# A change to a kernel

A Trainium2 kernel in raw Bass. Each change is traced through the code before it is run; then its result is given, and at the end why.

## The inputs

From the reference program:

~~~python
kernel_name = 'mk_flamingo_gated_d2_seqx_r8_b06e83'
~~~

The reference program's inputs, by name, type and shape:

~~~text
x: float32 [8, 256, 128]
ctx_1024: float32 [8, 512, 128]
g_xattn: float32 [2]
g_ffn: float32 [2]
L0_xattn_Wq: float32 [128, 128]
L0_xattn_bq: float32 [128]
L0_xattn_Wk: float32 [128, 128]
L0_xattn_bk: float32 [128]
L0_xattn_Wv: float32 [128, 128]
L0_xattn_bv: float32 [128]
L0_xattn_Wo: float32 [128, 128]
L0_xattn_bo: float32 [128]
L0_ffn_gate_w: float32 [8, 128]
L0_ffn_gate_b: float32 [8]
L0_ffn_w1: float32 [8, 512, 128]
L0_ffn_b1: float32 [8, 512]
L0_ffn_w2: float32 [8, 128, 512]
L0_ffn_b2: float32 [8, 128]
L1_xattn_sa_wq: float32 [128, 128]
L1_xattn_sa_bq: float32 [128]
L1_xattn_sa_wk: float32 [128, 128]
L1_xattn_sa_bk: float32 [128]
L1_xattn_sa_wv: float32 [128, 128]
L1_xattn_sa_bv: float32 [128]
L1_xattn_ln1_g: float32 [128]
L1_xattn_ln1_b: float32 [128]
L1_xattn_ca_wq: float32 [128, 128]
L1_xattn_ca_bq: float32 [128]
L1_xattn_ca_wk: float32 [128, 128]
L1_xattn_ca_bk: float32 [128]
L1_xattn_ca_wv: float32 [128, 128]
L1_xattn_ca_bv: float32 [128]
L1_xattn_ln2_g: float32 [128]
L1_xattn_ln2_b: float32 [128]
L1_xattn_fc1_w: float32 [128, 512]
L1_xattn_fc1_b: float32 [512]
L1_xattn_fc2_w: float32 [512, 128]
L1_xattn_fc2_b: float32 [128]
L1_xattn_ln3_g: float32 [128]
L1_xattn_ln3_b: float32 [128]
L1_ffn_g1: float32 [128]
L1_ffn_g2: float32 [128]
L1_ffn_wq: float32 [128, 128]
L1_ffn_wk: float32 [128, 32]
L1_ffn_wv: float32 [128, 32]
L1_ffn_wo: float32 [128, 128]
L1_ffn_gate: float32 [128, 4]
L1_ffn_w1: float32 [4, 128, 384]
L1_ffn_w2: float32 [4, 384, 128]
L1_ffn_w3: float32 [4, 128, 384]
~~~

## The kernel

This version passes the check below. Parts that the changes do not touch are left out, as marked.

~~~python
from contextlib import ExitStack
import numpy as np
import concourse.bass as bass
import concourse.mybir as mybir
from concourse.alu_op_type import AluOpType as ALU
F32 = mybir.dt.float32
BF16 = mybir.dt.bfloat16
ACT = mybir.ActivationFunctionType
AX = mybir.AxisListType
P = 128
D = 128
B = 8
SQ = 256
QT = SQ // P
SC = 512
HEADS = 16
HD = D // HEADS
PARTS = 3
ROWS = PARTS * PARTS * HD
MROW = 96
KROWS = MROW + PARTS
GH = 4
NG = HEADS // GH
VW = 32
# ... lines 25 to 30 stand in the diff
E1, H1 = 4, 384
HF = 512
BLK = 512
NBLK = B * SQ // BLK
BT = BLK // P
EPS = 1e-5
EPS_RMS = 1.1920928955078125e-07
class Lin:
    def __init__(self, k, m=0):
        self.k, self.m = k, m
    def __add__(self, o):
        return Lin(self.k + o.k, self.m + o.m) if isinstance(o, Lin) else Lin(self.k + o, self.m)
    def __sub__(self, o):
        return self + (-o)
    def __mul__(self, c):
        return Lin(self.k * c, self.m * c)
    def half(self):
        return Lin(self.k // 2, self.m // 2)
    def odd(self):
        return self.k % 2
    def on(self, j):
        return self.k if j is None or self.m == 0 else j * self.m + self.k
class Att:
    def __init__(self, n, name, keys, own_kv, rope, wo, tail):
        self.n, self.name, self.keys, self.own_kv, self.rope, self.wo, self.tail = n, name, keys, own_kv, rope, wo, tail
# ... lines 56 to 58 left out
        self.gs = self.slots // NG
        self.lead = 2 * self.gs + self.gs // 2
ATTS = [
    Att(0, "att0", SC, False, False, True, "gate"),
    Att(1, "att1", SQ, True, False, False, "affine"),
    Att(2, "att2", SC, False, False, False, "affine"),
    Att(3, "att3", SQ, True, True, True, "rms"),
# ... lines 66 to 72 stand in the diff
    def number(steps, iters):
        uses = sum(s[3] for s in steps)
        out = []
        for kind, b, arg, use in steps:
            out.append((kind, b, arg, Lin(count[0], uses if iters else 0) if use else None))
            count[0] += use
        if iters:
            count[0] += uses * (iters - 1)
        segs.append((iters, out))
    def s_units(b, s, out, u):
        out.append(("S", b, (s, u), 0))
        if u == 1 and s % gs == gs - 1:
            out.append(("maxsplit", b, s // gs, 0))
    def project(b):
        return [("q", b, None, 1), ("k", b, None, 1)]
    def output(b):
        it = {6: [("ctx", b, 0, 1)], 7: [("ctx", b, 1, 1)], 15: [("nT", b, None, 1)]}
        if a.wo:
            it[8] = [("aT", b, None, 1)]
            it[11] = [("proj", b, None, 1)]
            it[14] = [("apply", b, None, 0)]
        else:
            it[8] = [("resid", b, None, 0)]
            it[12] = [("apply", b, None, 0)]
        return it
    def body(b, first, left):
        items = {p: [] for p in range(16)}
        def put(p, *steps):
            items[p] += list(steps)
        put(M0, ("maxT", b, 1, 1))
        if left >= 1:
            put(LQ, ("loadqk", b + 1, None, 0))
        if not first:
            put(LR, ("loadres", b - 1, None, 0))
        put(M0 + 4, ("maxT", b, 2, 1))
        put(M0 + 8, ("maxT", b, 3, 1))
        if left >= 1:
            put(M0 + 12, ("maxT", b + 1, 0, 1))
        if left >= 2:
            put(2, ("q", b + 2, None, 1), ("qsplit", b + 2, None, 0))
            put(4, ("k", b + 2, None, 1), ("ksplit", b + 2, 0, 0))
            put(5, ("qstore", b + 2, None, 0))
            if a.kt > 2:
                put(9, ("ksplit", b + 2, 1, 0))
            put(10 if a.kt == 2 else 14, ("kstore", b + 2, None, 0))
# ... lines 118 to 124 stand in the diff
            put(LI, ("loadin", b + 3, None, 0))
        out = []
        for s in range(sl):
            out.append(("E", b, s, 0))
# ... lines 129 to 134 left out
            out += items[per * s]
            if s >= gs or not first:
                out.append(("AV", b if s >= gs else b - 1, ((s // gs - 1) % NG, s % gs), 0))
# ... lines 138 to 142 left out
    pre = [("loadin", Lin(b), None, 0) for b in range(2)]
    for b in range(2):
        pre += project(Lin(b)) + [("qsplit", Lin(b), None, 0), ("ksplit", Lin(b), 0, 0)]
        if a.kt > 2:
            pre.append(("ksplit", Lin(b), 1, 0))
        pre += [("qstore", Lin(b), None, 0), ("kstore", Lin(b), None, 0)]
        if b == 0:
            pre += [("loadqk", Lin(0), None, 0), ("v", Lin(0), None, 1), ("loadin", Lin(2), None, 0)]
            for s in range(a.lead):
                for u in range(2):
                    s_units(Lin(0), s, pre, u)
    pre.append(("maxT", Lin(0), 0, 1))
    number(pre, None)
    number(body(Lin(0), True, 7), None)
    iters = (B - 4) // 2
    number(body(Lin(1, 2), False, 3) + body(Lin(2, 2), False, 3), iters)
# ... lines 159 to 170 stand in the diff
        def sb(name, shape, dt=F32):
            return es.enter_context(nc.sbuf_tensor(name, shape, dt))
        def sem(name):
            return es.enter_context(nc.semaphore(name))
        def scratch(name, shape, dt=F32):
            return nc.dram_tensor(name, shape, dt, kind="Internal").ap()
        T = B * SQ
        feat = {n: scratch(f"feat_{n}", (P, T)) for n in ("att0", "moe0", "att1", "att2", "ffn", "att3", "moe1")}
# ... lines 179 to 182 left out
        RES = {"att0": ("x", "x1"), "att1": ("z", "y1"), "att2": ("y1", "y2"), "att3": ("z4", "u")}
        NEXT = {"att0": "moe0", "att1": "att2", "att2": "ffn", "att3": "moe1"}
# ... lines 185 to 187 left out
        misc = es.enter_context(nc.psum_tensor("misc", [P, 512], F32))
# ... lines 189 to 207 left out
        nhalf = sb("nhalf", [P, BT])
        epss = sb("epss", [P, 2, BT])
        zeros = sb("zeros", [P, QT, GH])
        zero8 = zeros[:, :, :]
# ... lines 212 to 228 left out
        Kst = sb("Kst", [P, 2, HEADS, SC], BF16)
        Qst = sb("Qst", [P, 2, HEADS, SQ], BF16)
        Vx = sb("Vx", [P, 2, SC // P, HEADS, VW])
# ... lines 232 to 246 left out
        att = sb("att", [P, QT, D])
# ... lines 248 to 251 left out
        nT = sb("nT", [P, SQ])
        stats = sb("stats", [P, BT, 6])
# ... lines 254 to 256 left out
        hid = prob[:, 0:4, :].rearrange("p a (b c) -> p (a b) c", b=2)
        gated = prob[:, 4:8, :].rearrange("p a (b c) -> p (a b) c", b=2)
        fin = sb("fin", [P, 2, BLK])
# ... lines 260 to 263 left out
        lg = sb("lg", [P, BT, E0])
        lg2 = sb("lg2", [P, BT, E0])
        lg3 = sb("lg3", [P, BT, E0])
        lg4 = sb("lg4", [P, BT, E0])
        oh1 = sb("oh1", [P, BT, E0])
        mx = sb("mx", [P, BT])
        mn = sb("mn", [P, BT])
        ohb = sb("ohb", [P, BT, E0], BF16)
        ohT = sb("ohT", [E0, BLK], BF16)
        ohTf = sb("ohTf", [E0, BLK])
# ... lines 274 to 280 stand in the diff
        k_stored = [sem("k_stored0"), sem("k_stored1")]
        qk_loaded = [sem("qk_loaded0"), sem("qk_loaded1")]
        rows_landed = [sem("rows_landed0"), sem("rows_landed1")]
        res_loaded = [sem("res_loaded0"), sem("res_loaded1")]
        out_stored = [sem("out_stored0"), sem("out_stored1")]
# ... lines 286 to 295 left out
        q_split = sem("q_split")
        k_split = sem("k_split")
        max_split = sem("max_split")
# ... lines 299 to 304 stand in the diff
        f_norm = sem("f_norm")
        gate_ready = sem("gate_ready")
        exp_in = sem("exp_in")
# ... lines 308 to 312 left out
        gated_used = sem("gated_used")
        y_filled = sem("y_filled")
        y_ready = sem("y_ready")
# ... lines 316 to 322 stand in the diff
        for name in order:
# ... lines 324 to 337 stand in the diff
                ga_at += NBLK * {"norm0": 0, "moe0": E0 * 4, "ffn": 0, "moe1": E1 * 3}[name]
                mask_at += NBLK * {"norm0": 0, "moe0": E0, "ffn": 0, "moe1": E1}[name]
                gate_at += NBLK * {"norm0": 0, "moe0": 1, "ffn": 0, "moe1": 1}[name]
                yb_at += NBLK * (name != "norm0")
# ... lines 342 to 350 stand in the diff
        CONSTS = 16 * 6
        WEIGHTS = 16 * (16 + 11)
        WEIGHTS2 = WEIGHTS + 16 * 5
        STORED0 = [next(p["stored"] for p in plan if p["name"] == a.name) for a in ATTS]
        V_USE = {}
        for ph in plan:
            if "att" in ph:
                for iters, steps in ph["segs"]:
                    for st in steps:
                        if st[0] == "v":
                            V_USE[(ph["name"], st[1].k, st[1].m)] = st[3]
        def v_made(a, b):
            if (a.name, b.k, b.m) in V_USE:
# ... lines 364 to 369 stand in the diff
        def batch_no(a, b):
            return b + B * a.n
        def group_no(a, b, g):
            return (b + B * a.n) * NG + g
# ... lines 374 to 378 left out
        def value(eng, c, j):
            return c.on(j) if j is None or c.m == 0 else eng.snap(c.on(j))
        def run_att(eng, ph, step_fn):
            for iters, steps in ph["segs"]:
                if iters:
                    with eng.Fori(0, iters) as j:
                        for st in steps:
# ... lines 386 to 390 left out
        def _(sp):
# ... lines 392 to 395 left out
            def weight(dst, src):
                sp.dma_start(dst, src).then_inc(weights_loaded, 16)
# ... lines 398 to 404 left out
            count_regs = [sp.alloc_register(f"count{i}") for i in range(2)]
            def early(c, j, i):
                if j is None or c.m == 0:
# ... lines 408 to 420 stand in the diff
                    sp.dma_start(dst[:, par, :, :], rows[src][blk, :].rearrange("(t p) d -> p t d", p=P)) \
                        .then_inc(f_loaded[par], 16)
            def store_block(ph, i):
                name, f, par = ph["name"], FF[ph["name"]], i % 2
                blk = slice(i * BLK, (i + 1) * BLK)
                if f["norm"]:
                    sp.wait_ge(misc_drained, ph["misc"] + tail_misc(ph, i) + 1)
                    nxt = {"norm0": "att0", "moe0": "att1", "ffn": "att3"}[name]
                    sp.dma_start(feat[nxt][:, blk], fT[:, :]).then_inc(out_stored[par], 16)
                else:
                    sp.wait_ge(y_ready, ph["y"] + i + 1)
                    sp.wait_ge(f_norm, 3 * NBLK + i + 1)
                for src, dst in {"norm0": [], "moe0": [(ft1, "x2"), (ft2, "z")], "ffn": [(ft2, "x3"), (ft3, "z4")],
                                 "moe1": [(ft1, "out")]}[name]:
                    sp.dma_start(rows[dst][blk, :].rearrange("(t p) d -> p t d", p=P), src[:, :, :]) \
                        .then_inc(out_stored[par], 16)
            def att_step(a, kind, b, arg, m, j):
                n = batch_no(a, b)
# ... lines 439 to 444 stand in the diff
                    sp.dma_start(inT[:, par, :], src[at]).then_inc(in_loaded[par], 16)
                    if not a.own_kv:
                        sp.dma_start(ctxT[:, par, :], dram["ctxT"][at]).then_inc(in_loaded[par], 16)
                elif kind == "qstore":
                    before = early(n.half() * 96, j, 0)
                    sp.wait_ge(q_split, (n + 1).on(j))
                    if n.m or n.k >= 2:
                        sp.wait_ge(qk_loaded[par], before)
# ... lines 453 to 458 left out
                elif kind == "loadqk":
                    stored_q = early((n.half() + 1) * 16, j, 0)
                    stored_k = early((n.half() + 1) * 32, j, 1)
# ... lines 462 to 467 stand in the diff
                    w = PARTS * HD
                    for r in range(PARTS):
                        sp.dma_start(Qst[w * r:w * r + w, par, :, :], q_src).then_inc(qk_loaded[par], 16)
                    sp.wait_ge(k_stored[par], stored_k)
                    for r in range(PARTS):
                        sp.dma_start(Kst[w * r:w * r + w, par, :, 0:a.keys],
                                     k_src[HD * r:HD * r + w, :, 0:a.keys]).then_inc(qk_loaded[par], 16)
                elif kind == "maxT":
                    sp.wait_ge(misc_drained, (m + 1).on(j))
                    sp.dma_start(Qst[MROW:MROW + PARTS, par, GH * arg:GH * arg + GH, :], mrow[:, arg % 2, :]) \
                        .then_inc(rows_landed[arg % 2], 16)
                elif kind == "loadres":
                    src = rows[RES[a.name][0]].rearrange("(b t p) d -> b p t d", p=P, t=QT)
                    sp.dma_start(res[:, par, :, :], src[b.on(j)]).then_inc(res_loaded[par], 16)
                elif kind == "nT":
                    at = value(sp, b, j)
                    sp.wait_ge(misc_drained, (m + 1).on(j))
                    dst = rows[RES[a.name][1]].rearrange("(b t p) d -> b p t d", p=P, t=QT)
                    own = newres if a.tail != "affine" else normed
                    sp.dma_start(dst[at], own[:, par, :, :]).then_inc(out_stored[par], 16)
# ... lines 488 to 494 stand in the diff
                    load_block(ph, 0)
                    load_block(ph, 1)
                    for n, i in WI.items():
# ... lines 498 to 514 left out
                elif "att" in ph:
# ... lines 516 to 521 left out
                    run_att(sp, ph, att_step)
                else:
                    load_block(ph, 0)
                    load_block(ph, 1)
                    for i in range(NBLK):
                        store_block(ph, i)
                        if i + 2 < NBLK:
                            load_block(ph, i + 2)
            sp.wait_ge(out_stored[0], plan[-1]["stored"] + 16 * NBLK // 2)
# ... lines 531 to 543 stand in the diff
                po.tensor_tensor(r[:, c0:c1], src[:, c0:c1], parts[:, 0, c0:c1], ALU.subtract)
                po.drain()
                po.tensor_copy(parts[:, 1, c0:c1], r[:, c0:c1])
                po.drain()
                return po.tensor_tensor(parts[:, 2, c0:c1], r[:, c0:c1], parts[:, 1, c0:c1], ALU.subtract)
            def att_step(a, kind, b, arg, m, j):
                n = batch_no(a, b)
                if kind == "qsplit":
                    split(qf, qp, rq, 0, SQ, q_ready, (n + 1).on(j), j).then_inc(q_split, 1)
                elif kind == "ksplit":
                    last = split(kf, kp, rk, SQ * arg, SQ * arg + SQ, k_ready, (n + 1).on(j), j)
                    if arg == a.kt // 2 - 1:
                        last.then_inc(k_split, 1)
                elif kind == "maxsplit":
                    g = group_no(a, b, arg)
                    po.drain()
                    po.wait_ge(s_drained, (slot_no(a, b, (arg + 1) * a.gs) * 2).on(j))
                    if g.m or g.k >= 4:
                        po.wait_ge(rows_landed[arg % 2], (g.half() * 16 - 16).on(j))
                    src = nmax[:, arg, :, :]
                    r3 = mres[:, 0, :].rearrange("p (a b) -> p a b", a=QT)
                    r4 = mres[:, 1, :].rearrange("p (a b) -> p a b", a=QT)
                    dst = mparts[:, arg, :, :, :]
                    po.tensor_tensor(dst[:, :, 0, :], src, zero8, ALU.add)
                    po.drain()
                    po.tensor_tensor(r3, src, dst[:, :, 0, :], ALU.subtract)
                    po.drain()
                    po.tensor_copy(dst[:, :, 1, :], r3)
                    po.drain()
                    po.tensor_tensor(dst[:, :, 2, :], r3, dst[:, :, 1, :], ALU.subtract).then_inc(max_split, 1)
                elif kind in ("resid", "proj"):
                    po.drain()
                    po.wait_ge(stats_ready, (n + 1).on(j))
                    rsqrt(QT, 2 if a.tail == "rms" else 1).then_inc(rstd_ready, 1)
            def rsqrt(t, how):
                if how == 2:
                    po.tensor_tensor(rin[:, 0:t], mv[:, 0:t, 0], mv[:, 0:t, 0], ALU.mult)
                    po.drain()
                    po.tensor_tensor(rin[:, 0:t], rin[:, 0:t], mv[:, 0:t, 1], ALU.add)
                    po.drain()
                    po.tensor_tensor(rin[:, 0:t], rin[:, 0:t], epss[:, 1, 0:t], ALU.add)
                else:
                    po.tensor_tensor(rin[:, 0:t], mv[:, 0:t, 1], epss[:, 0, 0:t], ALU.add)
                po.drain()
                return po.tensor_tensor(rstd[:, 0:t], rin[:, 0:t], nhalf[:, 0:t], ALU.pow)
            for ph in plan:
                if "att" in ph:
# ... lines 591 to 602 stand in the diff
            act.activation(tg[:, :], gates[:, :], ACT.Tanh)
            act.activation(maskb[:, :, :], mask_f[:, :, :], ACT.Copy)
            act.activation(sel_b[:, :, :], sel_f[:, :, :], ACT.Copy)
# ... lines 606 to 612 stand in the diff
                if kind == "E":
                    c = slot_no(a, b, arg)
                    act.wait_ge(e_filled, (c + 1).on(j))
                    back = arg - RING
                    if b.m or b.k > 0 or back >= 0:
                        gb = group_no(a, b, 0) + back // a.gs
                        act.wait_ge(av_filled, (gb + 1).on(j))
                    act.activation(prob[:, arg % RING, :], e_ps[:, arg % 2, :], ACT.Exp).then_inc(probs_ready, 1)
                elif kind == "AV" and arg[1] == a.gs - 1:
                    act.wait_ge(av_filled, (group_no(a, b, arg[0]) + 1).on(j))
                    act.activation(OT[:, par, arg[0], :], av_ps[:, 0:SQ], ACT.Copy).then_inc(av_drained, 1)
# ... lines 624 to 643 left out
                elif kind == "maxT":
                    gn = group_no(a, b, arg)
                    act.wait_ge(misc_filled, (m + 1).on(j))
                    if gn.m or gn.k >= 2:
                        act.wait_ge(rows_landed[arg % 2], (gn.half() * 16).on(j))
                    act.activation(mrow[:, arg % 2, :], misc[0:PARTS * GH, :].bitcast(BF16)[:, 0:SQ], ACT.Copy) \
# ... lines 650 to 653 left out
                elif kind == "nT":
                    act.wait_ge(misc_filled, (m + 1).on(j))
                    act.wait_ge(out_stored[1 - par], ((b + 1).half() * 32 + STORED0[a.n]).on(j))
                    act.activation(nT[:, :], misc[:, 0:SQ], ACT.Copy).then_inc(misc_drained, 1)
# ... lines 658 to 664 stand in the diff
                    elif kind == "choose" and name == "moe1":
                        act.wait_ge(exp_in, i + 1)
                        act.activation(lg3[:, :, 0:E1], lg2[:, :, 0:E1], ACT.Exp).then_inc(exp_out, 1)
                    elif kind == "y":
                        act.wait_ge(y_filled, ph["y"] + i + 1)
                        if i:
                            act.wait_ge(misc_filled, ph["misc"] + FF_ORDER[name].index(("back", i - 1)) + 1)
                        bias = cols[:, CI["fc2_b"]:CI["fc2_b"] + 1] if name == "ffn" else 0.0
                        act.activation(ysb[:, :], av_ps[:, :], ACT.Identity, bias=bias).then_inc(y_ready, 1)
                    elif isinstance(kind, tuple) and kind[0] == "h":
                        e, t = kind[1:]
                        c = i * f["hid"] + e * f["tiles"] + t
                        act.wait_ge(hid_filled, ph["hid"] + c + 1)
                        if name == "ffn":
                            if c >= 8:
                                act.wait_ge(gated_used, ph["hid"] + c - 7)
                            act.activation(hid[:, c % 8, :], hid_ps[:, c % 4, :], ACT.Relu,
                                           bias=fc1b[:, t:t + 1]).then_inc(hid_ready, 1)
                        elif name == "moe0":
                            if c >= 8:
                                act.wait_ge(gated_ready, c - 7)
                            act.activation(hid[:, c % 8, :], hid_ps[:, c % 4, :], ACT.Relu,
                                           bias=b1_0[:, e, t:t + 1]).then_inc(hid_ready, 1)
                        else:
                            if c >= 8:
# ... lines 690 to 703 stand in the diff
                for i in range(t):
                    ve.bn_stats(stats[:, i, :], src[:, i, :])
                ve.drain()
                for i in range(t):
                    last = ve.bn_aggr(mv[:, i, :], stats[:, i, :])
# ... lines 709 to 719 left out
            def att_step(a, kind, b, arg, m, j):
# ... lines 721 to 739 left out
                elif kind in ("q", "k") and a.rope:
                    first = 0 if kind == "q" else 2
# ... lines 742 to 744 left out
                    stored, per = (q_stored, 16) if kind == "q" else (k_stored, 32)
                    ve.wait_ge(stored[1 - par], ((n + 1).half() * per).on(j))
# ... lines 747 to 775 left out
                elif kind in ("resid", "proj"):
                    ve.drain()
                    ve.wait_ge(res_loaded[par], ((n.half() + 1) * 16).on(j))
                    ve.wait_ge(out_stored[par], (b.half() * 32 + STORED0[a.n]).on(j))
# ... lines 780 to 789 left out
                            ve.scalar_tensor_tensor(out=new, in0=t3, scalar=tg[:, GI["att0"]:GI["att0"] + 1],
                                                    in1=old, op0=ALU.mult, op1=ALU.add)
# ... lines 792 to 811 left out
            def one_hot(dst, src, e, top):
                bc = [P, BT, e]
                io = iota[:, E0 - e:E0].unsqueeze(1).to_broadcast(bc)
# ... lines 815 to 821 left out
                ve.drain()
                ve.tensor_tensor(dst, mn[:, :].unsqueeze(2).to_broadcast(bc), io, ALU.is_equal)
                ve.drain()
# ... lines 825 to 830 stand in the diff
                    stored = ph["stored"] + 16 * f["stores"] * ((i + 1) // 2)
                    if kind == "norm":
                        ve.wait_ge(f_loaded[par], loaded)
                        stats_of(fres[:, par, :, :], BT).then_inc(f_stats, 1)
                        ve.wait_ge(f_rstd, ph["fstat"] + i + 1)
# ... lines 836 to 838 left out
                    elif kind == "gate":
                        ve.wait_ge(misc_filled, idx + 1)
                        e = f["experts"]
                        src = misc[:, 0:BT * e].rearrange("p (t e) -> p t e", e=e)
                        ve.drain()
                        if name == "moe0":
                            ve.tensor_tensor(lg[:, :, :], src, gb0[:, :].unsqueeze(1).to_broadcast([P, BT, E0]),
                                             ALU.add).then_inc(misc_drained, 1)
                        else:
                            ve.tensor_copy(lg[:, :, 0:E1], src).then_inc(misc_drained, 1)
                    elif kind == "choose":
# ... lines 850 to 854 left out
                        else:
# ... lines 856 to 881 left out
                            ve.tensor_tensor(oh1[:, :, 0:E1], l3, wide(mn), ALU.mult).then_inc(gate_ready, 1)
                    elif kind == "spread":
                        ve.wait_ge(misc_filled, idx + 1)
                        if i:
                            ve.wait_ge(mask_filled, ph["mask"] + i * f["experts"])
# ... lines 887 to 890 left out
                        else:
                            ve.tensor_copy(ohTf[0:E1, :], misc[0:E1, :]).then_inc(misc_drained, 1)
                    elif isinstance(kind, tuple) and kind[0] == "h" and name != "ffn":
                        e, t = kind[1:]
                        c = i * f["hid"] + e * f["tiles"] + t
                        ve.wait_ge(hid_ready, ph["hid"] + c + 1)
                        if c >= 8:
                            ve.wait_ge(gated_used, ph["hid"] + c - 7)
                        mk = i * f["experts"] + e
                        ve.wait_ge(mask_filled, ph["mask"] + mk + 1)
# ... lines 901 to 903 left out
                        else:
                            ve.wait_ge(hid_filled, ph["hid"] + c + 1)
# ... lines 906 to 910 left out
                    elif kind == "back":
                        ve.wait_ge(misc_filled, idx + 1)
                        ve.wait_ge(f_loaded[par], loaded)
                        ve.wait_ge(out_stored[1 - par], stored)
# ... lines 915 to 930 left out
                    elif kind == "tail2":
                        ve.wait_ge(f_rstd, ph["fstat"] + i * f["stats"] + 1)
                        if name == "moe0":
                            if i:
                                ve.wait_ge(misc_filled, ph["misc"] + FF_ORDER[name].index(("nT", i - 1)) + 1)
# ... lines 936 to 944 left out
                            ve.scalar_tensor_tensor(out=ft2[:, :, :], in0=t3, scalar=tg[:, GI["ffn"]:GI["ffn"] + 1],
                                                    in1=fres2[:, par, :, :], op0=ALU.mult, op1=ALU.add)
                            stats_of(ft2, BT).then_inc(f_stats, 1)
                    elif kind == "tail3":
                        ve.wait_ge(f_rstd, ph["fstat"] + i * f["stats"] + 2)
                        apply_norm(ft3, ft2, BT)
                        stats_of(ft3, BT).then_inc(f_stats, 1)
                    elif kind == "tail4":
                        ve.wait_ge(f_rstd, ph["fstat"] + i * f["stats"] + 3)
# ... lines 954 to 957 left out
            for ph in plan:
                if "att" in ph:
                    run_att(ve, ph, att_step)
                else:
                    ff_block(ph)
# ... lines 963 to 969 stand in the diff
            def att_step(a, kind, b, arg, m, j):
                n = batch_no(a, b)
                par = b.odd()
# ... lines 973 to 975 left out
                if kind == "S":
                    s, u = arg
# ... lines 978 to 982 left out
                    if a.kt == 4:
                        last = pe.matmul(s_ps[:, u, :], Qst[0:ROWS, par, s, u * P:u * P + P],
                                         Kst[0:ROWS, par, s, :], start=True, stop=True)
# ... lines 986 to 999 left out
                elif kind == "E":
                    c = slot_no(a, b, arg)
                    if arg % a.gs == 0:
                        g = group_no(a, b, arg // a.gs)
                        pe.wait_ge(rows_landed[(arg // a.gs) % 2], (g.half() * 16 + 16).on(j))
# ... lines 1005 to 1020 left out
                elif kind == "AV":
                    g, t0 = arg
                    gn = group_no(a, b, g)
                    if t0 == 0:
                        pe.wait_ge(probs_ready, (slot_no(a, b, (g + 1) * a.gs)).on(j))
# ... lines 1026 to 1052 left out
                elif kind == "maxT":
                    pe.wait_ge(max_split, (group_no(a, b, arg) + 1).on(j))
# ... lines 1055 to 1058 left out
                elif kind == "ctx":
                    if arg == 0:
                        pe.wait_ge(av_drained, (group_no(a, b, NG - 1) + 1).on(j))
# ... lines 1062 to 1064 left out
                elif kind == "aT":
                    for t in range(QT):
                        last = pe.transpose(misc[:, t * P:t * P + P], att[:, t, :], ident[:, :])
# ... lines 1068 to 1073 left out
                elif kind == "nT":
                    pe.wait_ge(norm_ready, (n + 1).on(j))
                    for t in range(QT):
                        last = pe.transpose(misc[:, t * P:t * P + P], normed[:, par, t, :], ident[:, :])
                    last.then_inc(misc_filled, 1)
            def ff_block(ph):
# ... lines 1080 to 1085 stand in the diff
                    x = fin[:, par, :]
                    if kind == "nT":
                        src = {"norm0": ft3, "moe0": ft2, "ffn": ft1}[name]
                        pe.wait_ge(f_norm, ph["fnorm"] + i + 1)
                        for t in range(BT):
# ... lines 1091 to 1097 stand in the diff
                            last = pe.matmul(misc[:, t * e:t * e + e], x[:, t * P:t * P + P], gw[:, :], start=True,
                                             stop=True)
                        last.then_inc(misc_filled, 1)
                    elif kind == "spread":
                        pe.wait_ge(gate_ready, ph["gate"] + i + 1)
                        for t in range(BT):
                            if name == "moe0":
                                last = pe.transpose(misc[0:E0, :].bitcast(BF16)[:, t * P:t * P + P], ohb[:, t, :],
                                                    identb[:, :])
                            else:
                                last = pe.transpose(misc[0:E1, t * P:t * P + P], oh1[:, t, 0:E1], ident[:, :])
                        last.then_inc(misc_filled, 1)
                    elif kind == "mask0":
                        pe.wait_ge(misc_drained, ph["misc"] + FF_ORDER[name].index(("spread", i)) + 1)
# ... lines 1112 to 1115 left out
                    elif isinstance(kind, tuple) and kind[0] == "mask":
                        e = kind[1]
                        mk = i * f["experts"] + e
                        if mk >= 2:
                            pe.wait_ge(gated_ready, ph["ga"] + (mk - 1) * f["tiles"])
                        if name == "moe0":
                            pe.matmul(s_ps[:, mk % 2, :], sel_b[:, e, :], ohT[:, :], start=True, stop=True) \
                                .then_inc(mask_filled, 1)
                        else:
                            pe.matmul(s_ps[:, mk % 2, :], sel_f[0:E1, e, :], ohTf[0:E1, :], start=True, stop=True) \
                                .then_inc(mask_filled, 1)
                    elif isinstance(kind, tuple) and kind[0] == "h":
                        e, t = kind[1:]
                        c = i * f["hid"] + e * f["tiles"] + t
                        if name == "moe1":
                            if c >= 2:
                                pe.wait_ge(gated_ready, ph["ga"] + c - 1)
                            pe.matmul(hid_ps[:, 2 * (c % 2), :], w1_1[:, e, t * P:t * P + P], x, start=True, stop=True)
                            pe.matmul(hid_ps[:, 2 * (c % 2) + 1, :], w3_1[:, e, t * P:t * P + P], x, start=True,
# ... lines 1135 to 1141 stand in the diff
                                pe.wait_ge(hid_ready, ph["hid"] + c - 3)
                            w = fc1[:, t * P:t * P + P] if name == "ffn" else w1_0[:, e, t * P:t * P + P]
                            pe.matmul(hid_ps[:, c % 4, :], w, x, start=True, stop=True).then_inc(hid_filled, 1)
                    elif isinstance(kind, tuple) and kind[0] == "down":
                        e, t = kind[1:]
                        c = i * f["hid"] + e * f["tiles"] + t
                        if name == "ffn":
                            pe.wait_ge(hid_ready, ph["hid"] + c + 1)
                            w, src = fc2[:, t, :], hid[:, c % 8, :]
                        else:
                            pe.wait_ge(gated_ready, ph["ga"] + c + 1)
                            w = w2_0[:, e, t, :] if name == "moe0" else w2_1[:, e, t, :]
                            src = gated[:, c % 8, :]
                        first = e == 0 and t == 0 and name != "moe0"
                        end = e == f["experts"] - 1 and t == f["tiles"] - 1
                        mm = pe.matmul(av_ps[:, :], w, src, start=first, stop=end)
                        mm.then_inc(gated_used, 1)
                        if end:
                            pe.wait_ge(gated_used, ph["hid"] + c + 1)
# ... lines 1161 to 1166 left out
            for n, ph in enumerate(plan):
                if n == 1:
                    pe.wait_ge(weights_loaded, WEIGHTS)
                if ph["name"] == "ffn":
                    pe.wait_ge(weights_loaded, WEIGHTS2)
                if "att" in ph:
                    run_att(pe, ph, att_step)
                else:
                    ff_block(ph)
def ff_steps(name, experts, tiles, lag):
    out = []
    if name == "norm0":
        for i in range(NBLK):
            out += [("norm", i), ("nT", i)]
        return out
    def tail(i):
        if name == "moe1":
            return [("back", i)]
        if name == "moe0":
            return [("back", i), ("tail2", i), ("nT", i)]
# ... lines 1187 to 1198 stand in the diff
            for p, s in zip(pos, t0):
                extra.setdefault(p, []).append(s)
        if i + 1 < NBLK and name != "ffn":
            pos = {"moe0": [19, 20, 30], "moe1": [5, 6, 10]}[name]
            for p, s in zip(pos, gate(i + 1)):
                extra.setdefault(p, []).append(s)
        for n in range(len(work) + lag):
            if n < len(work):
                e, t = work[n]
                if t == 0 and name != "ffn":
                    out.append((("mask", e), i))
                out.append((("h", e, t), i))
            if n >= lag:
                out.append((("down", *work[n - lag]), i))
            out += extra.get(n, [])
# ... lines 1214 to 1222 stand in the diff
    a = {k: np.asarray(v) for k, v in inputs.items()}
    f32 = np.float32
    c = np.ascontiguousarray
    perm = np.array([h * HD + d for d in range(HD) for h in range(HEADS)])
    kv_of = np.array([(h // 4) * HD + d for d in range(HD) for h in range(HEADS)])
    swap = np.array([h * HD + (d + HD // 2) % HD for d in range(HD) for h in range(HEADS)])
    kv_swap = np.array([(h // 4) * HD + (d + HD // 2) % HD for d in range(HD) for h in range(HEADS)])
    v_of = np.array([(h // 4) * HD + d for h in range(HEADS) for d in range(HD)])
    wts = np.stack([
# ... lines 1232 to 1236 left out
    vecs = np.stack([a["L0_xattn_bo"], a["L0_xattn_bv"], a["L1_xattn_sa_bv"], a["L1_xattn_ca_bv"],
# ... lines 1238 to 1279 left out
~~~

## The check

Each version is built for the chip and then run in the instruction-level simulator with its race detector on. The run must end, and the outputs must be finite and agree with the reference within bounds. A version can fail by a data race, a semaphore race, a deadlock, NaN or inf, wrong values, a read of memory that it has not written, or a refusal by the build. The simulator fills memory that was never written with NaN and refuses most reads of bytes that still belong to an earlier tile.

## Change 1, to the kernel above

~~~diff
--- before.py
+++ after.py
@@ -25,6 +25,7 @@
 SCALE = float(HD) ** -0.5
 RING = 8
 M0 = 1
+TWO_ONES = float(np.array(0x3F803F80, np.uint32).view(np.float32))
 LQ, LR, LI = 1, 4, 12
 BIG = -1.0e30
 E0, H0 = 8, 512
@@ -66,7 +67,7 @@
 ]
 SLOT0 = [sum(a.slots for a in ATTS[:n]) * B for n in range(4)]
 IN0 = [sum((1 if a.own_kv else 2) for a in ATTS[:n]) * 16 * B // 2 for n in range(4)]
-def att_steps(a, misc0):
+def att_steps(a, misc0, split_post):
     gs, sl = a.gs, a.slots
     segs = []
     count = [misc0]
@@ -118,7 +119,6 @@
         if not first:
             for p, st in output(b - 1).items():
                 put(p, *st)
-            put(15, ("store", b - 1, None, 0))
         if left >= 1:
             put(10, ("v", b + 1, None, 1))
         if left >= 3:
@@ -159,12 +159,10 @@
     for b in range(2 * iters + 1, B):
         number(body(Lin(b), False, B - 1 - b), None)
     last = Lin(B - 1)
-    post = [("loadres", last, None, 0)] + [("AV", last, (NG - 1, p), 0) for p in range(gs)]
-    for p, st in sorted(output(last).items()):
-        post += st
-    post.append(("store", last, None, 0))
-    number(post, None)
-    return segs, count[0]
+    post = [st for p, sts in sorted(output(last).items()) for st in sts]
+    tail = [("loadres", last, None, 0)] + [("AV", last, (NG - 1, p), 0) for p in range(gs)]
+    number(tail if split_post else tail + post, None)
+    return segs, post, count[0]
 def program(nc, dram, outs):
     es = ExitStack()
     with es:
@@ -274,7 +272,7 @@
         tmp = sb("tmp", [P, 512])
         const_loaded = sem("const_loaded")
         weights_loaded = sem("weights_loaded")
-        zeroed = sem("zeroed")
+        operands_set = sem("operands_set")
         consts_made = sem("consts_made")
         in_loaded = [sem("in_loaded0"), sem("in_loaded1")]
         q_stored = [sem("q_stored0"), sem("q_stored1")]
@@ -299,6 +297,7 @@
         stats_ready = sem("stats_ready")
         rstd_ready = sem("rstd_ready")
         norm_ready = sem("norm_ready")
+        fin_loaded = [sem("fin_loaded0"), sem("fin_loaded1")]
         f_loaded = [sem("f_loaded0"), sem("f_loaded1")]
         f_stats = sem("f_stats")
         f_rstd = sem("f_rstd")
@@ -316,7 +315,7 @@
         plan = []
         misc_at = 0
         stored_at = 0
-        fstat_at = fnorm_at = fload_at = 0
+        fstat_at = fnorm_at = fload_at = fin_at = 0
         hid_at = mask_at = ga_at = gate_at = yb_at = 0
         order = ["norm0", "att0", "moe0", "att1", "att2", "ffn", "att3", "moe1"]
         atts = {a.name: a for a in ATTS}
@@ -324,14 +323,17 @@
             ph = {"name": name, "misc": misc_at, "stored": stored_at}
             if name in atts:
                 ph["att"] = atts[name]
-                ph["segs"], misc_at = att_steps(atts[name], misc_at)
+                ph["segs"], post, misc_at = att_steps(atts[name], misc_at, name in ("att0", "att2", "att3"))
                 stored_at += 2 * 16 * B // 2
             else:
-                ph.update(fstat=fstat_at, fnorm=fnorm_at, fload=fload_at, hid=hid_at, mask=mask_at,
+                if name != "norm0":
+                    ph["before"], ph["post"] = plan[-1]["att"], post
+                ph.update(fstat=fstat_at, fnorm=fnorm_at, fload=fload_at, fin=fin_at, hid=hid_at, mask=mask_at,
                           ga=ga_at, gate=gate_at, y=yb_at)
-                misc_at += NBLK * {"norm0": 1, "moe0": 4, "ffn": 2, "moe1": 3}[name]
+                misc_at += len(FF_ORDER[name])
                 stored_at += 16 * NBLK // 2 * {"norm0": 1, "moe0": 3, "ffn": 3, "moe1": 1}[name]
-                fload_at += 16 * NBLK // 2 * {"norm0": 1, "moe0": 2, "ffn": 3, "moe1": 3}[name]
+                fload_at += 16 * NBLK // 2 * {"norm0": 1, "moe0": 1, "ffn": 2, "moe1": 2}[name]
+                fin_at += 16 * NBLK // 2 * (name != "norm0")
                 fstat_at += NBLK * {"norm0": 1, "moe0": 1, "ffn": 3, "moe1": 0}[name]
                 fnorm_at += NBLK * {"norm0": 1, "moe0": 1, "ffn": 1, "moe1": 0}[name]
                 hid_at += NBLK * {"norm0": 0, "moe0": E0 * 4, "ffn": 4, "moe1": E1 * 3}[name]
@@ -342,9 +344,9 @@
             plan.append(ph)
         FF = {
             "norm0": dict(misc=1, loads=1, stats=1, norm=1, stores=1),
-            "moe0": dict(misc=4, loads=2, stats=1, norm=1, stores=3, experts=E0, tiles=4, lag=4),
-            "ffn": dict(misc=2, loads=3, stats=3, norm=1, stores=3, experts=1, tiles=4, lag=4),
-            "moe1": dict(misc=3, loads=3, stats=0, norm=0, stores=1, experts=E1, tiles=3, lag=3),
+            "moe0": dict(misc=4, loads=1, stats=1, norm=1, stores=3, experts=E0, tiles=4, lag=4),
+            "ffn": dict(misc=2, loads=2, stats=3, norm=1, stores=3, experts=1, tiles=4, lag=4),
+            "moe1": dict(misc=3, loads=2, stats=0, norm=0, stores=1, experts=E1, tiles=3, lag=3),
         }
         for f in FF.values():
             f["hid"] = f.get("experts", 0) * f.get("tiles", 0)
@@ -364,6 +366,12 @@
                 return V_USE[(a.name, b.k, b.m)] + 1
             base = V_USE[(a.name, 2, 2)]
             return Lin(base.k + (b.k - 2) * (base.m // 2) + 1, base.m if b.m else 0)
+        def post_misc(ph, k):
+            key = (("post", k), 0)
+            return Lin(ph["misc"] + FF_ORDER[ph["name"]].index(key)) if key in FF_ORDER[ph["name"]] else None
+        def post_step(step_fn, ph, k):
+            kind, b, arg, use = ph["post"][k]
+            step_fn(ph["before"], kind, b, arg, post_misc(ph, k), None)
         def tail_misc(ph, i):
             return FF_ORDER[ph["name"]].index(("nT", i))
         block = es.enter_context(nc.Block())
@@ -408,13 +416,15 @@
                     return c.k
                 sp.reg_mov(count_regs[i], c.on(j))
                 return count_regs[i]
+            def load_fin(name, i):
+                sp.dma_start(fin[:, i % 2, :], feat[name][:, i * BLK:(i + 1) * BLK]).then_inc(fin_loaded[i % 2], 16)
             def load_block(ph, i):
                 name, f = ph["name"], FF[ph["name"]]
                 par = i % 2
                 if i >= 2:
                     sp.wait_ge(out_stored[par], ph["stored"] + 16 * f["stores"] * (i // 2))
-                if name != "norm0":
-                    sp.dma_start(fin[:, par, :], feat[name][:, i * BLK:(i + 1) * BLK]).then_inc(f_loaded[par], 16)
+                if name != "norm0" and i >= 2:
+                    load_fin(name, i)
                 blk = slice(i * BLK, (i + 1) * BLK)
                 for dst, src in {"norm0": [(fres, "x")], "moe0": [(fres, "x1")], "ffn": [(fres, "y2"), (fres2, "x2")],
                                  "moe1": [(fres, "u"), (fres2, "x3")]}[name]:
@@ -439,6 +449,11 @@
                 par = b.odd()
                 if kind == "loadin":
                     at = value(sp, b, j)
+                    if a.name == "att2" and b.m == 0 and b.k <= 3:
+                        count = STORED0[1] + 32 * ((b.k // 2 + 1) if b.k < 3 else B // 2)
+                        sp.wait_ge(out_stored[par], count)
+                        if b.k == 3:
+                            sp.wait_ge(out_stored[1 - par], count)
                     if b.m or b.k >= 2:
                         sp.wait_ge(misc_filled, v_made(a, b - 2).on(j))
                     src = feat[a.name].rearrange("p (b c) -> b p c", c=SQ)
@@ -462,6 +477,8 @@
                     if b.m or b.k >= 2:
                         used = value(sp, slot_no(a, b - 1, 0), j)
                         sp.wait_ge(e_filled, used)
+                    if a.n == 0 and b.m == 0 and b.k == 0:
+                        sp.wait_ge(operands_set, 1)
                     sp.wait_ge(q_stored[par], stored_q)
                     q_src = q_scr[par].rearrange("t (d h) c -> (t d) h c", h=HEADS)
                     k_src = k_scr[par].rearrange("t (d h) c -> (t d) h c", h=HEADS)
@@ -488,7 +505,15 @@
                     dst = feat[NEXT[a.name]].rearrange("p (b c) -> b p c", c=SQ)
                     sp.dma_start(dst[at], nT[:, :]).then_inc(out_stored[par], 16)
             for ph in plan:
-                if ph["stored"]:
+                if "post" in ph:
+                    first = STORED0[ph["before"].n]
+                    sp.wait_ge(out_stored[0], first + 64)
+                    sp.wait_ge(out_stored[1], first + 64)
+                    load_fin(ph["name"], 0)
+                    load_fin(ph["name"], 1)
+                    for k, st in enumerate(ph["post"]):
+                        att_step(ph["before"], st[0], st[1], st[2], post_misc(ph, k), None)
+                if ph["stored"] and not (ph["name"] == "att2"):
                     sp.wait_ge(out_stored[0], ph["stored"])
                     sp.wait_ge(out_stored[1], ph["stored"])
                 if ph["name"] == "norm0":
@@ -531,13 +556,15 @@
             sp.wait_ge(out_stored[1], plan[-1]["stored"] + 16 * NBLK // 2)
         @block.gpsimd
         def _(po):
-            for tile, value in ((Kst[64:P, :, :, :], 0.0), (Qst[64:P, :, :, :], 0.0), (nhalf[:, :], -0.5),
-                                (Vx[:, :, :, :, :], 0.0), (epss[:, 0, :], EPS), (epss[:, 1, :], EPS_RMS), (zero8, 0.0)):
-                po.memset(tile, value)
-                po.drain()
-            po.memset(Kst[MROW:P, :, :, :], 1.0)
+            po.memset(nhalf[:, :], -0.5)
+            po.memset(epss[:, 0, :], EPS)
+            po.memset(epss[:, 1, :], EPS_RMS)
+            po.memset(zero8, 0.0)
+            po.memset(Kst[64:P, :, :, :].bitcast(F32), 0.0)
+            po.memset(Qst[64:P, :, :, :].bitcast(F32), 0.0)
             po.drain()
-            po.memset(Vx[:, :, :, :, HD:HD + 1], 1.0).then_inc(zeroed, 1)
+            def ones_rows():
+                po.memset(Kst[MROW:P, :, :, :].bitcast(F32), TWO_ONES).then_inc(operands_set, 1)
             def split(src, parts, r, c0, c1, sem_in, count, j):
                 po.drain()
                 po.wait_ge(sem_in, count)
@@ -591,12 +618,16 @@
                     run_att(po, ph, att_step)
                 else:
                     f = FF[ph["name"]]
+                    for st in ph.get("post", ()):
+                        att_step(ph["before"], st[0], st[1], st[2], None, None)
                     for i in range(NBLK):
                         for s in range(f["stats"]):
                             po.drain()
                             po.wait_ge(f_stats, ph["fstat"] + i * f["stats"] + s + 1)
                             rms = ph["name"] == "ffn" and s == 2
                             rsqrt(BT, 2 if rms else 1).then_inc(f_rstd, 1)
+                    if ph["name"] == "norm0":
+                        ones_rows()
         @block.scalar
         def _(act):
             act.wait_ge(const_loaded, CONSTS)
@@ -606,7 +637,6 @@
             act.activation(identb[:, :], ident[:, :], ACT.Copy)
             act.activation(qbias[:, :], cols[:, :], ACT.Copy, scale=SCALE).then_inc(consts_made, 1)
             act.wait_ge(consts_made, 1)
-            act.wait_ge(weights_loaded, WEIGHTS)
             def att_step(a, kind, b, arg, m, j):
                 n = batch_no(a, b)
                 par = b.odd()
@@ -658,7 +688,9 @@
             def ff_block(ph):
                 name, f = ph["name"], FF[ph["name"]]
                 for kind, i in FF_STEPS[name]:
-                    if kind == "nT":
+                    if kind[0] == "post":
+                        post_step(att_step, ph, kind[1])
+                    elif kind == "nT":
                         act.wait_ge(misc_filled, ph["misc"] + FF_ORDER[name].index((kind, i)) + 1)
                         act.wait_ge(out_stored[1 - i % 2], ph["stored"] + 16 * f["stores"] * ((i + 1) // 2))
                         act.activation(fT[:, :], misc[:, :], ACT.Copy).then_inc(misc_drained, 1)
@@ -690,14 +722,18 @@
                                 act.wait_ge(gated_ready, NBLK * E0 * 4 + c - 7)
                             act.activation(hid[:, c % 8, :], hid_ps[:, 2 * (c % 2), :], ACT.Silu) \
                                 .then_inc(hid_ready, 1)
-            for ph in plan:
+            for n, ph in enumerate(plan):
+                if n == 1:
+                    act.wait_ge(weights_loaded, WEIGHTS)
                 if "att" in ph:
                     run_att(act, ph, att_step)
                 else:
                     ff_block(ph)
         @block.vector
         def _(ve):
-            ve.wait_ge(zeroed, 1)
+            ve.memset(Vx[:, :, :, :, :], 0.0)
+            ve.drain()
+            ve.memset(Vx[:, :, :, :, HD:HD + 1], 1.0)
             ve.wait_ge(consts_made, 1)
             def stats_of(src, t):
                 ve.drain()
@@ -825,6 +861,9 @@
             def ff_block(ph):
                 name, f = ph["name"], FF[ph["name"]]
                 for kind, i in FF_STEPS[name]:
+                    if kind[0] == "post":
+                        post_step(att_step, ph, kind[1])
+                        continue
                     par = i % 2
                     idx = ph["misc"] + (FF_ORDER[name].index((kind, i)) if (kind, i) in FF_ORDER[name] else 0)
                     loaded = ph["fload"] + 16 * f["loads"] * (i // 2 + 1)
@@ -963,7 +1002,6 @@
         @block.tensor
         def _(pe):
             pe.wait_ge(consts_made, 1)
-            pe.wait_ge(zeroed, 1)
             def take_misc(m, j):
                 if m.m or m.k > 0:
                     pe.wait_ge(misc_drained, m.on(j))
@@ -1080,6 +1118,9 @@
                 name, f = ph["name"], FF[ph["name"]]
                 ybase = {"moe0": 0, "ffn": 1, "moe1": 2}.get(name, 0)
                 for kind, i in FF_STEPS[name]:
+                    if kind[0] == "post":
+                        post_step(att_step, ph, kind[1])
+                        continue
                     par = i % 2
                     if (kind, i) in FF_ORDER[name]:
                         take_misc(Lin(ph["misc"] + FF_ORDER[name].index((kind, i))), None)
@@ -1091,7 +1132,7 @@
                             last = pe.transpose(misc[:, t * P:t * P + P], src[:, t, :], ident[:, :])
                         last.then_inc(misc_filled, 1)
                     elif kind == "gate":
-                        pe.wait_ge(f_loaded[par], ph["fload"] + 16 * f["loads"] * (i // 2 + 1))
+                        pe.wait_ge(fin_loaded[par], ph["fin"] + 16 * (i // 2 + 1))
                         e = f["experts"]
                         gw = gw0 if name == "moe0" else gw1
                         for t in range(BT):
@@ -1135,7 +1176,7 @@
                                       stop=True).then_inc(hid_filled, 1)
                         else:
                             if name == "ffn" and t == 0:
-                                pe.wait_ge(f_loaded[par], ph["fload"] + 16 * f["loads"] * (i // 2 + 1))
+                                pe.wait_ge(fin_loaded[par], ph["fin"] + 16 * (i // 2 + 1))
                                 if ph["y"] + i:
                                     pe.wait_ge(y_ready, ph["y"] + i)
                             if c >= 4:
@@ -1187,12 +1228,14 @@
         return [("back", i), ("tail2", i), ("tail3", i), ("tail4", i), ("nT", i)]
     def gate(i):
         return [("gate", i), ("choose", i), ("spread", i)] if name != "ffn" else []
-    out += gate(0)
+    post = [(("post", k), 0) for k in range(5 if name == "ffn" else 6)]
+    g0 = gate(0)
+    out += g0[:1] + post[:2] + g0[1:2] + post[2:-2] + g0[2:]
     for i in range(NBLK):
         if name != "ffn":
             out.append(("mask0", i))
         work = [(e, t) for e in range(experts) for t in range(tiles)]
-        extra = {}
+        extra = {} if i else {POST_AT[name][0]: post[-2:-1], POST_AT[name][1]: post[-1:]}
         if i:
             t0 = tail(i - 1)
             pos = {"moe0": [3, 12, 16], "moe1": [3], "ffn": [1, 2, 3, 4, 5]}[name]
@@ -1214,9 +1257,12 @@
         out.append(("y", i))
     out += tail(NBLK - 1)
     return out
+POST_AT = {"moe0": (2, 5), "ffn": (4, 6), "moe1": (1, 3)}
 FF_STEPS = {"norm0": ff_steps("norm0", 0, 0, 0), "moe0": ff_steps("moe0", E0, 4, 4), "ffn": ff_steps("ffn", 1, 4, 4),
             "moe1": ff_steps("moe1", E1, 3, 2)}
-FF_ORDER = {n: [s for s in st if s[0] in ("nT", "gate", "spread", "back")] for n, st in FF_STEPS.items()}
+POST_USES = {"moe0": (0, 1, 2, 3, 5), "ffn": (0, 1, 4), "moe1": (0, 1, 2, 3, 5)}
+FF_ORDER = {n: [s for s in st if s[0] in ("nT", "gate", "spread", "back")
+                or (s[0][0] == "post" and s[0][1] in POST_USES[n])] for n, st in FF_STEPS.items()}
 def kernel(**inputs):
     import concourse.bacc as bacc
     from concourse.bass_utils import run_bass_kernel_spmd
~~~

### Trace

1. Hunks in order.
- `TWO_ONES`: fp32 constant with bits 0x3F803F80.
- `att_steps` gains `split_post`, loses both "store" steps, returns `post`.
- Semaphores: `zeroed` becomes `operands_set`; `fin_loaded[0..1]` is new.
- Plan: `before`, `post`, `fin`; `misc_at += len(FF_ORDER[name])`; `fload_at` and `loads` drop by one.
- `post_misc`, `post_step`: misc numbers for post steps.
- SP: `load_fin`; att2 `loadin` waits; `operands_set` wait in `loadqk`; early `fin` loads plus post steps; phase wait skipped for att2.
- Pool: memsets through fp32 bitcast, `ones_rows` after norm0, post steps before the rsqrt loop.
- ACT: `weights_loaded` wait moved behind norm0; post steps.
- DVE: `Vx` memsets; `zeroed` wait gone; post steps.
- PE: `zeroed` wait gone; post steps; `fin_loaded` waits.
- `ff_steps`, `POST_AT`, `POST_USES`, `FF_ORDER`: post placement.

2. Post lists. With `wo` (att0, att3) sorted keys give ctx0, ctx1, aT, proj, apply, nT: six steps, misc users 0,1,2,3,5, as in `POST_USES`. Without `wo` (att2): ctx0, ctx1, resid, apply, nT: users 0,1,4, which agrees. `s[0][0] == "post"` on a string gives a letter, so the short circuit protects `POST_USES["norm0"]`. Misc totals are 21, 11, 17, all numbered from `FF_ORDER`. For att1 `split_post` is false and the numbered tail keeps its post.

3. Placement. ffn has 4 work items and lag 4, so n runs 0..7 and positions 4 and 6 exist; moe0 (2,5) and moe1 (1,3) exist too. At i=0 the gate(1) positions 19,20,30 and 5,6,10 miss them. No printed handler names "store", so its removal drops no visible wait.

4. Bitcasts. `Kst` rows end in 512 bf16, giving 256 fp32 words; start partitions 64 and 96. 0x3F80 is bf16 1.0, so each word holds two ones. The `po.drain()` lies between the zero memset and `ones_rows`, and more drains follow in norm0.

5. Readers of the constant rows. `operands_set` fires on the last memset. SP waits for it before the first `loadqk`, whose DMAs write rows 0..71 and so overlap rows 64..71. Batch 1's `loadqk` is issued later on SP, behind the same wait. PE reads `Kst`/`Qst` after `qk_loaded` (that wait is in lines left out). The maxT DMA into `Qst[96:99]` is issued after too. `nhalf` and `epss` are read by Pool after `po.drain()`. The chain closes on `sp.wait_ge(operands_set, 1)`.

6. `Vx`. DVE memsets it, then `stats_of` opens with `ve.drain()` before the first `f_stats` increment. PE's first transpose waits `f_norm`, later on DVE, so every att0 access follows the memsets.

7. ACT weights. In norm0 ACT executes only the `fT` copy from `misc`; weights are waited at n=1.

8. Early `fin` loads. STORED0[0]: norm0 adds 16·2·1 = 32. Each batch's nT adds 32 on its parity. `first + 64` means batches 0,2 and 1,3 stored, exactly blocks 0 and 1 (512 columns each). By then SP has issued batches 0..6: parity 0 stands to reach first+128, parity 1 first+96. Could increments of batch 4 fill the count of 64? Batch 4's nT store follows `misc_drained` from ACT, which waited `out_stored[1-par]` for batch 3's count; batch 3's copy waited batch 2's count (`(b+1).half()*32`, b=3 gives 64). Batch 5 likewise follows ACT's wait at b=4 for 64 on parity 1. So 64 was reached before later stores were issued, and the value is one ACT already waits on. Earlier readers of `fin` (previous ff phase's PE matmuls) precede that phase's stores, waited at the attention's start. For ffn those are moe0's, covered by att1's phase wait.

9. `fin_loaded` counts. Each phase adds 32 per parity; PE waits `fin+16` for i=0,1 and `fin+32` for i=2,3. Load i=2 follows `out_stored[0] >= stored + 16·stores`, that is block 0's stores, behind y(0) and all reads of `fin[0]`. Block 3 contains batch 7; its load comes after `out_stored[1] >= stored`, which includes batch 7's 32. `f_loaded` now counts only `fres` loads, matching `loads` 1, 2, 2.

10. Deadlock in moe0. Order: gate0, ctx0, ctx1, choose0, aT, proj, spread0, mask0, work, apply at n=2, nT at n=5. SP issues both `fin` loads, blocks on nT's `misc_drained`, stores, waits `stored`, then loads `fres`. `fres` is first needed at back(0), in block 1. Pool's post proj needs `stats_ready` from DVE's proj, which precedes every `f_stats`. The nT store precedes `store_block(0)`, so `out_stored` counts stay ordered. ACT's wait at b=7 is 128+first on parity 0, met by batch 6. No cycle appears.

11. PSUM reuse. Removing the barrier puts ff matmuls directly after the last AV. mask0 in moe0 waits for spread's drain, behind proj and ctx0, which waits `av_drained` for the last group; ACT's Exp reads and the `av_ps` copy precede that. For ffn, ctx0 and ctx1 come first on PE, so `hid_ps` and `av_ps` writes follow `av_drained`. gate0 touches only `misc` via `take_misc`. `hid`/`gated` alias `prob`; ACT writes `hid` after `hid_filled`, from PE matmuls behind the AV reads, whose completion `av_filled` marked.

12. Shared SBUF temporaries on DVE. choose0 uses `lg*`, `mx`, `mn`; post proj and apply use `t3`, `mv`, `rstd`, `stats`. The ff tail first touches those in block 1, after apply. Whether `fres` or `ft1..3` alias attention tiles is in lines left out; `fres` loads stay behind the nT store of batch 7.

13. att2 without phase wait. STORED0[1] marks att1's start. loadin 0 and 1 wait +32 on their parity (att1 batches 0, 1), loadin 2 waits +64 on parity 0, loadin 3 waits +128 on both, so all of att1 is stored before loadin 4 and later. loadres of batch 0 comes at LR=4 in body(1), after loadin 3 at LI=12 in body(0); `y1` is complete. The value +32: batch 2's store follows ACT's wait at b=1 for +32 on parity 0, and parity 1 follows b=2's wait for +32. These values are unambiguous.

14. Does `inT` get overwritten early? att2's loadin 0,1 have no `misc_filled` wait, but SP issues them after att1's last nT step, which waited `misc_drained` past every q, k, v use. `ctxT` was last read before att1. Misc numbering runs on unbroken, and q/k stores keep their global `n` waits. att2's first out-store needs ACT's wait at STORED0[2] on parity 1, DVE's resid waits STORED0[2] on its own parity.

15. Weighing. No printed line yields a fault. The riskiest new accesses are the early `fin` load, closed by `sp.wait_ge(out_stored[1], first + 64)`, and att2's early `inT` load, closed by SP's nT wait on `misc_drained`. A residual risk of a data race lies in aliasing within unprinted lines. The forecast is a pass.

Verdict before the run: it passes the check (chance of passing: 62 in 100).

### Result

The version failed with a data race.

~~~text
RaceCondition: Serialization hazard (Pool instruction with Q7 core 4 writing SBUF partitions 64-79 then Pool instruction with Q7 core 0 writing SBUF partitions 64-79): the earlier instruction is Pool instruction #8 and engine Pool is only synchronized with Pool instructions through #4 when the current instruction issues; two Q7 cores both reading, or both writing, the same 16 SBUF partitions at the same time can corrupt data and hang the Pool engine (seen on trn2 hardware). Make the Pool engine wait for the earlier instruction's completion before it issues the current one.
Earlier instruction:
I-1291 :  PL Memset out=[dt.float32@zeros_set:[[8, 128], [1, 8]]] mode=Const constant=0 
Current instruction:
I-1292 :  PL Memset out=[dt.float32@Kst_set+524288:[[8192, 64], [1, 8192]]] mode=Const constant=0 
~~~

## Trying a fix

Pool compute instructions count their Q7 cores from the operand's start partition. `po.memset(zero8, 0.0)`, the earlier instruction #8, spans 128 partitions from 0, so core 4 writes 64-79. The current memset of `Kst[64:P, :, :, :]` starts at 64, so core 0 writes 64-79. Pool is synchronized only through #4, because the change replaced a loop with `po.drain()` after every memset by a run of memsets without one. A repair can complete the full-width memsets before the first one at 64; `Kst` and `Qst` share a start and need nothing between them. The same slip stands in `ones_rows`: the last `rsqrt` power of norm0 writes 96-111 with core 6, then `Kst[MROW:P, :, :, :]` writes them with core 0. A drain opening `ones_rows` closes that.

~~~diff
--- before.py
+++ after.py
@@ -561,8 +561,10 @@
             po.memset(epss[:, 1, :], EPS_RMS)
             po.memset(zero8, 0.0)
+            po.drain()
             po.memset(Kst[64:P, :, :, :].bitcast(F32), 0.0)
             po.memset(Qst[64:P, :, :, :].bitcast(F32), 0.0)
             po.drain()
             def ones_rows():
+                po.drain()
                 po.memset(Kst[MROW:P, :, :, :].bitcast(F32), TWO_ONES).then_inc(operands_set, 1)
             def split(src, parts, r, c0, c1, sem_in, count, j):
~~~

The first drain completes `nhalf`, `epss` and `zero8` before the core mapping moves to partition 64; the second completes the last `rsqrt` before it moves to 96. The following `split` opens with its own drain, which covers the way back. No semaphore count or allocation changes, and a drain waits only on Pool's own work. The remaining risk is a fault hidden until now, in the early `fin` and `inT` loads or in tiles aliased by left-out lines. Chance of passing: 77 in 100.

The patched version passed the check.

The pass confirms that the two drains satisfy the check; no run tested either alone, so the need for the one in `ones_rows` rests on the core arithmetic, and the patched version was not run on a chip. The patch cures the fault, since Pool's earlier writes now complete before the core mapping moves. It gives up the overlap between Pool instructions at those two points; the bitcasts and early loads stay.

## Why change 1 failed

Two Q7 cores must not write the same 16 partitions at once, even where the tiles differ and no byte is shared. The rule comes from the message, which says that this can corrupt data and hang Pool, seen on trn2. The Trainium skill, "GPSIMD Engine Reference", states that consecutive Pool instructions are no barrier between cores. Before the change, the loop's `po.drain()` after each memset kept these writes apart.

The trace in hindsight. Step 4 stopped too early: "The `po.drain()` lies between the zero memset and `ones_rows`, and more drains follow in norm0." That sentence is true, but it covers only the two writes to the `Kst` rows and leaves out the order between Pool instructions on different tiles. No step listed the per-memset drains that went with the removed loop, and none compared the partition ranges of neighbouring Pool instructions, in the prologue or at `ones_rows`. The printed kernel and the diff together hold what that comparison needs.

Step 15's "No printed line yields a fault" is therefore false, and so is its forecast of a pass. By naming the early `fin` and `inT` loads as the riskiest accesses and leaving the residual race risk to unprinted lines, it looked past Pool's printed memsets. Step 5's close on `sp.wait_ge(operands_set, 1)` orders other engines only, not Pool against itself. The counts 21, 11, 17, 32 and 64 hold on recount, and the early loads that use the last two stand unchanged in the patched version, which passed.

To carry over. When a change removes `po.drain()` between consecutive GpSimd instructions, compare their partition ranges, counting the cores from each operand's start partition: where two different cores would both write, or both read, the same 16 partitions, a drain or wait must stand between the instructions, even on different tiles. The same holds where one core reads what a different core wrote in the instruction before.
